# A change to a kernel

A Trainium2 kernel in raw Bass. Each change is traced through the code before it is run; then its result is given, and at the end why.

## The inputs

From the reference program:

~~~python
kernel_name = 'mk_gnn_preln_d2_gnn_r16_4a58ac'
~~~

The reference program's inputs, by name, type and shape:

~~~text
x: float32 [5000, 64]
src: int32 [165000]
dst: int32 [165000]
edge_attr_64: float32 [165000, 64]
edge_weight: float32 [165000]
L0_gnn_encW: float32 [64, 64]
L0_gnn_encb: float32 [64]
L0_gnn_eencW: float32 [64, 64]
L0_gnn_eencb: float32 [64]
L0_gnn_convW1: float32 [4, 64, 128]
L0_gnn_convb1: float32 [4, 128]
L0_gnn_convLnG: float32 [4, 128]
L0_gnn_convLnB: float32 [4, 128]
L0_gnn_convW2: float32 [4, 128, 64]
L0_gnn_convb2: float32 [4, 64]
L0_gnn_t: float32 [4]
L0_gnn_normG: float32 [4, 64]
L0_gnn_normB: float32 [4, 64]
L0_gnn_linW: float32 [64, 64]
L0_gnn_linb: float32 [64]
~~~

## The kernel

This version passes the check below. Parts that the changes do not touch are left out, as marked.

~~~python
from contextlib import ExitStack
import concourse.bass as bass
from concourse import mybir
F32 = mybir.dt.float32
BF16 = mybir.dt.bfloat16
I32 = mybir.dt.int32
ALU = mybir.AluOpType
ACT = mybir.ActivationFunctionType
AX_X = mybir.AxisListType.X
P = 128
N, D, E, L = 5000, 64, 165000, 4
D2 = 2 * D
NT = N // 125
NPAD = P * NT
K = 12
W = P * K
NW = 54
HALF = NW * W
LAST = 4
LW = NW - LAST // 2 + LAST
FULLW = LW - LAST
EPAD = 2 * HALF
GT = 4
NG = K // GT
# ... lines 25 to 35 left out
NC_CHUNK = 5
CT = NT // NC_CHUNK
MC = 10
MT = NT // MC
# ... lines 40 to 43 left out
ROWS = EPAD // W
ROWS_REAL = E // W
assert B_PARTS * K == B_REAL and NPAD == 5120 and CPART * CTILE == FLAT and ZCOLS * P * NW * L == EPAD * D
class Chain:
    def __init__(self, eng, sem, base=0):
        self.eng, self.sem, self.base, self.n = eng, sem, base, 0
    def __call__(self, ins):
        self.n += 1
        ins.then_inc(self.sem, 1)
        self.eng.wait_ge(self.sem, self.base + self.n)
def gnn(nc, x, src, dst, edge_attr, edge_weight, encW, encb, eencW, eencb, W1, b1, lnG, lnB, W2, b2,
# ... lines 55 to 58 left out
    src_tile, wgt_tile, lo_tile, hi_tile = (dram(f"{n}_tile", [EPAD]) for n in ("src", "wgt", "lo", "hi"))
# ... lines 60 to 62 left out
    h_tab = dram("h_tab", [NPAD, D])
# ... lines 64 to 67 left out
    with ExitStack() as whole:
        def sb(name, shape, dt=F32, ctx=whole):
            return ctx.enter_context(nc.sbuf_tensor(name, shape, dt))[tuple([slice(None)] * len(shape))]
        def sem(name):
            return whole.enter_context(nc.semaphore(name))
# ... lines 73 to 76 left out
        last_idx = sb("last_idx", [P, NT], I32)
        first_idx = sb("first_idx", [P, NT], I32)
        win_hot = sb("win_hot", [P, LW])
        patch_i = sb("patch_i", [P, 3], I32)
        cpen = sb("cpen", [1, 1])
        x_acc = sb("x_acc", [P, NT, D])
        xin = sb("xin", [P, NT, D])
        h_cur = sb("h_cur", [P, NT, D])
        W1s = sb("W1s", [D + 1, L, D2])
        W2s = sb("W2s", [D2, L, D])
        lnGs = sb("lnGs", [D2, L])
        lnBs = sb("lnBs", [D2, L])
        ln_eps = sb("ln_eps", [P, 1])
        b2s = sb("b2s", [P, L, D])
        nGs = sb("nGs", [P, L, D])
        nBs = sb("nBs", [P, L, D])
        ts = sb("ts", [P, L])
# ... lines 94 to 99 stand in the diff
        turn = whole.enter_context(nc.psum_tensor("turn", [P, 1024], F32))[:, :]
        ps = [bank[:, i * 512:(i + 1) * 512] for bank, count in ((zl, 3), (rx, 3), (turn, 2)) for i in range(count)]
        with ExitStack() as c:
            dflat_i = sb("dflat_i", [P, FLAT], I32, c)
# ... lines 104 to 108 left out
            row_i = sb("node_row_i", [P, P + 1], I32, c)
            row_t_i = sb("node_col_i", [P, NT], I32, c)
# ... lines 111 to 125 left out
            before = sb("before", [P, NT], F32, c)
# ... lines 127 to 143 left out
            cleared, pool_made, id_made = sem("cleared"), sem("pool_made"), sem("id_made")
            in_dst, in_par, in_x, in_enc, in_bfirst, in_cpen = (
                sem(f"in_{n}") for n in ("dst", "par", "x", "enc", "bfirst", "cpen"))
            out_tabs, out_dst, out_pen, out_h = (
                sem(f"out_{n}") for n in ("tabs", "dst", "pen", "h"))
            dst_f, pen_f, bcnt_ok, bcnt_ps, tiles_ok, cnt_ok = (
                sem(f"has_{n}") for n in ("dstf", "penf", "bcnt", "bcntps", "tiles", "cnt"))
            hots_ok, tiles_ps, end1_ok, prev_ps, before_ps = (
                sem(f"has_{n}") for n in ("hots", "tilesps", "end1", "prevps", "beforeps"))
            xnT_ps, xnT_sb, enc_ps, enc_sb = (
                sem(f"has_{n}") for n in ("xnTps", "xnTsb", "encps", "encsb"))
            g_cleared, norm_v, norm_a, norm_g = (sem(n) for n in ("g_cleared", "norm_v", "norm_a", "norm_g"))
            RG = 5
            in_rows = [sem(f"in_rows{i}") for i in range(RG)]
            set_step = sem("set_step")
            N_CLEAR = 7
            with nc.Block() as block:
# ... lines 161 to 171 stand in the diff
                    sp.wait_ge(pen_f, 1)
                    sp.dma_start(run_pen[0:EPAD].rearrange("(p i) -> p i", i=FLAT), pen[:, :]).then_inc(out_pen, 16)
                    sp.dma_start(run_pen[EPAD:EPAD + 16].unsqueeze(0), pen_end[:, :]).then_inc(out_pen, 16)
                    sp.wait_ge(out_pen, 32)
                    sp.dma_start(cpen_b[:, :], run_pen[HALF:HALF + 1].unsqueeze(0)).then_inc(in_cpen, 16)
                    for k in range(NC_CHUNK):
                        sp.wait_ge(enc_sb, k + 1)
                        sp.dma_start(h_tab.rearrange("(p t) d -> p t d", t=NT)[:, k * CT:(k + 1) * CT, :],
                                     h_cur[:, k * CT:(k + 1) * CT, :]).then_inc(out_h, 16)
                    sp.wait_ge(cleared, N_CLEAR)
                    sp.wait_ge(g_cleared, 1)
                    sp.dma_start(sums[ZROW:ZROW + P, 0:D], ones[:, 0:D]).then_inc(out_tabs, 16)
# ... lines 184 to 189 stand in the diff
                    g.dma_start(b_first_i[:, :], dst[HALF:HALF + 1].partition_broadcast(P)).then_inc(in_bfirst, 16)
                    g.iota(row_i[:, :], [[NT, P + 1]], 0, 0).then_inc(pool_made, 1)
                    g.iota(row_t_i[:, :], [[1, NT]], -NT, 0).then_inc(pool_made, 1)
                    g.iota(node_i[:, :], [[1, NT]], 0, NT).then_inc(pool_made, 1)
                    g.iota(win_i[:, 0:FULLW], [[W, FULLW]], HALF, 0).then_inc(pool_made, 1)
                    g.iota(win_i[:, FULLW:LW + 1], [[W // 2, LAST + 1]], HALF + FULLW * W, 0).then_inc(pool_made, 1)
# ... lines 196 to 208 left out
                                    ALU.mult).then_inc(norm_g, 1)
                    g.wait_ge(tiles_ok, 1)
                    g.wait_ge(out_dst, 32)
# ... lines 212 to 217 stand in the diff
                    for p0, p1 in ((0, 112), (112, N // NT)):
                        a.dma_start(h_cur[p0:p1, :, :].rearrange("p t d -> p (t d)"),
# ... lines 220 to 224 left out
                    a.dma_start(attrW[D:D2, D:D2], eencW).then_inc(in_par, 16)
                    with nc.allow_non_contiguous_dma("columns of parameters, once"):
                        a.dma_start(attrB[0:D, :], eencb.unsqueeze(1)).then_inc(in_par, 16)
                        a.dma_start(attrB[D:D2, :], eencb.unsqueeze(1)).then_inc(in_par, 16)
# ... lines 229 to 235 left out
                    for dest, v in ((nGs, normG), (nBs, normB)):
                        a.dma_start(dest[:, 0:L - 1, :].rearrange("p l d -> p (l d)"),
                                    v[1:L, :].rearrange("l d -> (l d)").partition_broadcast(P)).then_inc(in_par, 16)
                        a.dma_start(dest[:, L - 1, :], v[0, :].partition_broadcast(P)).then_inc(in_par, 16)
# ... lines 240 to 254 left out
                def _(pe):
# ... lines 256 to 295 left out
                def _(v):
# ... lines 297 to 360 left out
                    v.wait_ge(enc_sb, NC_CHUNK)
# ... lines 362 to 370 left out
                    link(v.tensor_tensor(win_hot[:, :], win_le[:, 0:LW], win_le[:, 1:LW + 1], ALU.subtract))
# ... lines 372 to 387 left out
                    link(v.tensor_copy(first_idx[:, :], before[:, :]))
                    link(v.scalar_tensor_tensor(out=cnt_t[:, :], in0=cnt_r[:, :], scalar=-1.0 - ZROW, in1=has[:, :],
# ... lines 390 to 404 stand in the diff
            u = [sb(f"u{i}", [P, W], F32, c) for i in range(2)]
            segmax = sb("segmax", [P, W], F32, c)
# ... lines 407 to 409 left out
            st_all = sb("st_all", [P, 2, 2, K, D2], F32, c)
# ... lines 411 to 413 left out
            wmax = sb("wmax", [P, LW], F32, c)
            wjunk = sb("wjunk", [P, LW], F32, c)
            wmean = sb("wmean", [P, 3, L], F32, c)
            tcur = sb("tcur", [P, 2], F32, c)
            ncur = sb("ncur", [P, 2, D], F32, c)
            lncur = sb("lncur", [D2, 2], F32, c)
            W1c = sb("W1c", [D + 1, D2], F32, c)
            W2c = sb("W2c", [D2, D], F32, c)
            prow = sb("prow", [1, 4, D2], F32, c)
# ... lines 423 to 426 left out
            ptmp = sb("ptmp", [1, 2, D], F32, c)
            pagg = sb("pagg", [1, 2, D], F32, c)
# ... lines 429 to 453 stand in the diff
                sem(n) for n in ("z_ps", "u_ok", "l_ok", "diff_ok", "ex_ok", "max_ok", "sums_ok", "back_ps", "back_sb"))
            dve_step, node_step, centre_step, den_ok, tcur_ok, gather_go = (
                sem(n) for n in ("dve_step", "node_step", "centre_step", "den_ok", "tcur_ok", "gather_go"))
            carry_ok, prow_ps, pold_in, pdiff_ok, pexp_ok, pnew_ok, patched = (
                sem(n) for n in ("carry_ok", "prow_ps", "pold_in", "pdiff_ok", "pexp_ok", "pnew_ok", "patched"))
            hin_ok, hinT_ps, hinT_sb, y_ps, ysum_ok, yroot_ok, y_ok, yT_ps, zT_sb, o_ps = (
                sem(n) for n in ("hin_ok", "hinT_ps", "hinT_sb", "y_ps", "ysum_ok", "yroot_ok", "y_ok", "yT_ps", "zT_sb",
                                 "o_ps"))
            x_ok, xsum_ok, xroot_ok, ha_ok, h_ok, tab_out = (
                sem(n) for n in ("x_ok", "xsum_ok", "xroot_ok", "ha_ok", "h_ok", "tab_out"))
            at_ps, at_sb, heads_zero, load_go = sem("at_ps"), sem("at_sb"), sem("heads_zero"), sem("load_go")
            BU, AU = NG, 2
            idx_last_in, feat_out = sem("idx_last_in"), [sem(f"feat_out{i}") for i in range(2)]
            FT0 = 16
            LAST_LISTS = sum(E - h * HALF - FULLW * W - s * W // 2 > 0 for s in range(LAST) for h in range(2))
            Z0, U0, L0, M0, S0, BP0, BS0, A0, D0 = DEPTH, NG, 2, 2, 2, 2 * BU, BU + 1, 2, 1
            PAIRS = LW // 2
            FULL_PAIRS = FULLW // 2
            XG_LAYER = 32 * GT * FULLW // DEPTH + 32 * GT // 2 * LAST // DEPTH
            dn_in = [xg_in[n // NG][n % NG] for n in range(MC)]
# ... lines 474 to 483 left out
            with nc.Block() as block:
                @block.sync
                def _(sp):
# ... lines 487 to 494 left out
                    def load_penalties(g, w, b):
                        sp.wait_ge(max_ok, g + 1)
                        sp.wait_ge(l_ok, g + 1)
                        sp.sem_inc(load_go, 1)
# ... lines 499 to 510 left out
                    def load_small(g, s, b, first):
                        sp.wait_ge(z_ps, g + 1 - 2 + Z0)
                        at_ = FULLW * W + s * W // 2
                        if first:
                            for h in range(2):
                                kept = min(max(E - h * HALF - at_, 0), W // 2)
                                n, begin = (kept // (K // 2), h * HALF + at_) if kept else (P, 0)
                                piece = slice(begin, begin + n * K // 2)
                                sp.dma_start(ea[b][0:n, h, 0:K // 2, :], edge_attr[piece, :].rearrange("(p k) f -> p k f", k=K // 2)
                                             ).then_inc(ea_in[b], 16)
                        else:
                            sp.dma_start(turned[b][:, :, 0:GC // 2], feat_v[FULLW + s, :, :, 0:GC // 2]).then_inc(ea_in[b], 16)
                        sp.wait_ge(max_ok, g + 1)
                        sp.wait_ge(l_ok, g + 1)
                        sp.sem_inc(load_go, 1)
                        for h in range(2):
# ... lines 527 to 537 stand in the diff
                            for h in range(2):
                                n = min(max(E - h * HALF - at_, 0), W // 2) // (K // 2)
                                if n:
                                    sp.dma_start(idx_last[0:n, s, h, :], src[h * HALF + at_:h * HALF + at_ + n * K // 2]
                                                 .rearrange("(p k) -> p k", k=K // 2)).then_inc(idx_last_in, 16)
                    halves = sums[0:EPAD, :].rearrange("(h x) c -> h x c", h=2)
                    def store_small(g, s, b):
                        sp.wait_ge(back_sb, BU * (g + 1) + BS0)
                        begin = FULLW * W + s * W // 2
                        sp.dma_start(halves[:, begin:begin + W // 2, :].rearrange("h (p k) c -> p h (k c)", k=K // 2),
                                     st[b][:, :, 0:K // 2, :].rearrange("p h k c -> p h (k c)")).then_inc(st_out[b], 16)
# ... lines 549 to 552 left out
                    head_pieces = run_head[0:EPAD, :].rearrange("(g p i) d -> g p (i d)", g=L * NW, p=P)
                    def clear(g):
                        sp.dma_start(head_pieces[g], zeros[:, :]).then_inc(heads_zero, 16)
                    def store_nodes(k):
# ... lines 557 to 578 stand in the diff
                                load(l * LW + 2 * i + 2 + b, 2 * i + 2 + b, b, first)
                                if first:
                                    keep_features(2 * i + b, b)
                                store(l * LW + 2 * i + b, 2 * i + b, b)
                                clear(l * NW + 2 * i + b)
                        for b in range(2):
                            load_small(l * LW + FULLW + b, b, b, first)
                            if first:
                                keep_features(FULLW - 2 + b, b)
                            store(l * LW + FULLW - 2 + b, FULLW - 2 + b, b)
                            clear(l * NW + FULLW - 2 + b)
                        for b in range(2):
                            load_small(l * LW + FULLW + 2 + b, 2 + b, b, first)
                            if first:
                                keep_features(FULLW + b, b, GT // 2)
                            store_small(l * LW + FULLW + b, b, b)
                            clear(l * NW + FULLW + b)
                        for b in range(2):
                            if first:
                                keep_features(FULLW + 2 + b, b, GT // 2)
                            store_small(l * LW + FULLW + 2 + b, 2 + b, b)
                        for b in range(2):
                            sp.wait_ge(st_out[b], 16 * PAIRS * (l + 1) + 32)
                        sp.dma_start(pold.rearrange("p a d -> p (a d)"), sums[bass.ds(last, 1), :]).then_inc(pold_in, 16)
                        sp.dma_start(hrow[:, :], h_tab[bass.ds(split, 1), :]).then_inc(pold_in, 16)
                        sp.wait_ge(pnew_ok, l + 1)
                        sp.dma_start(h_tab[bass.ds(split, 1), :], hnew[:, :]).then_inc(patched, 16)
                        sp.wait_ge(patched, 32 * l + 16)
                        sp.dma_start(h_cur[:, bass.ds(split_t, 1), :], h_tab.rearrange("(p t) d -> p t d", t=NT)
                                     [:, bass.ds(split_t, 1), :]).then_inc(patched, 16)
                        for b in range(2):
                            sp.wait_ge(feat_out[b], 16 * PAIRS + FT0)
                            load((l + 1) * LW + b, b, b, False)
                        for k in range(MC):
                            sp.wait_ge(h_ok, MC * l + k + 1)
                            store_nodes(k)
                    layer(0, True)
                    with sp.Fori(1, L) as l:
                        layer(l, False)
                    sp.wait_ge(tab_out, 16 * MC * L + 16)
                    sp.wait_ge(out_lists, 16 * 5)
                    sp.wait_ge(out_tabs, 16 * (2 + ACCS))
                    sp.wait_ge(heads_zero, 16 * L * NW)
                    for b in range(2):
                        sp.wait_ge(ea_in[b], 32 * PAIRS + 16 * (PAIRS * (L - 1) + 1))
                        sp.wait_ge(rp_in[b], rp_count(L, 0, GT))
                @block.gpsimd
                def _(g_):
                    def window(g, w, l, b, gt=GT, small=None):
                        if small is None:
                            g_.wait_ge(idx_ok, l * FULLW + w + 1)
                            g_.sem_inc(gather_go, 1)
                        for k in range(NG * gt):
                            if k == 0:
                                g_.wait_ge(z_ps, g + 1 - DEPTH + Z0)
                                g_.sem_inc(gather_go, 1)
                            for h in range(2):
# ... lines 636 to 648 stand in the diff
                            g_.wait_ge(st_out[b], 16 * PAIRS * (l + 1) + 32)
                            g_.sem_inc(gather_go, 1)
# ... lines 651 to 656 stand in the diff
                    pe.sem_inc(back_ps, BP0)
                    def forward(g, i, l, b, turn_, place, gt=GT):
                        pe.wait_ge(ea_in[b], ea_count(l, i))
                        first = isinstance(l, int)
                        for gr in range(NG if first else 0):
                            if gr == 0:
                                pe.wait_ge(at_sb, AU * g + A0)
                                pe.wait_ge(back_sb, BU * (g - 1) + BS0)
                            if gr == NG - 1:
                                pe.wait_ge(at_sb, AU * g + 1 + A0)
                            for j in range(gt):
                                for h in range(2):
                                    ins = pe.matmul(ps[6 + gr % 2][h * D:(h + 1) * D, j * P:(j + 1) * P],
                                                    ea[b][:, h, gr * gt + j, :], ident[:, :], start=True, stop=True)
                            if gr:
                                ins.then_inc(at_ps, 1)
                        pe.wait_ge(diff_ok, g + D0)
                        for gr in range(NG):
                            if first:
                                pe.wait_ge(at_sb, AU * g + max(gr, 1) + A0)
                            pe.matmul(ps[gr][:, 0:gt * P], attrW[:, :], (at if first else turned)[b][:, gr, 0:gt * P],
                                      start=True, stop=True)
                            pe.wait_ge(xg_in[place][gr], xg_count(l, turn_, gt, NG * place + gr))
# ... lines 680 to 684 left out
                    def back(g, b, gt=GT):
                        for r in range(2 * BU):
                            gr, s_ = r % NG, r // NG
# ... lines 688 to 699 left out
                    def layer(l):
# ... lines 701 to 714 left out
                        pe.wait_ge(back_sb, BU * (g0 + LW) + BS0)
# ... lines 716 to 719 left out
                        pe.wait_ge(u_ok, NG * (g0 + LW) + U0)
                        pe.wait_ge(patched, 32 * (l + 1))
                        base = MC * l
                        for k in range(MC + 1):
# ... lines 724 to 735 left out
                            if k < MC:
# ... lines 737 to 741 left out
                            if k:
# ... lines 743 to 745 left out
                                for j in range(MT):
                                    ins = pe.matmul(ps[2][:, j * D:(j + 1) * D], zT[:, j * P:(j + 1) * P], W2c[:, :],
                                                    start=True, stop=True)
                                ins.then_inc(o_ps, 1)
                    layer(0)
                    with pe.Fori(1, L) as l:
# ... lines 752 to 758 stand in the diff
                            a.dma_start(dest[r0:r1, :], lst[r0 * W:r1 * W].rearrange("(r i) -> r i", i=W)).then_inc(in_lists, 16)
                        a.dma_start(dest[ROWS_REAL:ROWS, 0:E - whole_rows], lst[whole_rows:E].unsqueeze(0)).then_inc(in_lists, 16)
                    a.sem_inc(u_ok, U0)
                    for b in range(2):
                        a.sem_inc(feat_out[b], FT0)
                    a.sem_inc(at_sb, A0)
                    a.sem_inc(l_ok, L0)
                    a.sem_inc(back_sb, BS0)
                    for b in range(2):
                        a.sem_inc(st_out[b], 32)
                    def logits(g, i, l, b, gt=GT):
                        width = NG * gt * P
                        banks = turn.rearrange("p (g c) -> p g c", g=2)
                        for n, (gr, count) in enumerate(((0, 2), (2, 1)) if isinstance(l, int) else ()):
# ... lines 773 to 776 left out
                            a.activation(at[b][:, gr:gr + count, 0:gt * P], banks[:, 0:count, 0:gt * P], ACT.Copy).then_inc(at_sb, 1)
# ... lines 778 to 788 left out
                    def empty(g, i, l, b, gt=GT):
                        a.wait_ge(st_out[b], 16 * (l * PAIRS + i) + 32)
                        for r in range(2 * BU):
                            gr, s_ = r % NG, r // NG
# ... lines 793 to 803 left out
                    def layer(l):
# ... lines 805 to 862 left out
                def _(v):
                    lists = idx_full.rearrange("p w h k -> p (w h k)")
                    v.wait_ge(idx_full_in, 32)
                    for b in range(DEPTH):
                        v.tensor_copy(idx[b].rearrange("p h k -> p (h k)"), lists[:, b * 2 * K:(b + 1) * 2 * K]).then_inc(idx_ok, 1)
                    v.sem_inc(max_ok, M0)
                    v.sem_inc(ha_ok, 1)
                    v.sem_inc(sums_ok, S0)
                    v.sem_inc(diff_ok, D0)
                    STEPS = 6
                    def next_lists(w, b):
                        v.tensor_copy(idx[b].rearrange("p h k -> p (h k)"), lists[:, bass.ds(w * 2 * K, 2 * K)]).then_inc(idx_ok, 1)
                    def window(g, w, i, l, b, place, width=W):
                        link = Chain(v, dve_step, g * STEPS)
                        v.wait_ge(l_ok, g + 1 + L0)
                        if width == W:
                            next_lists(w + DEPTH, place)
                        link(v.tensor_tensor_scan(rx[:, 0:width], rp[b][:, 0:width], zl[:, 0:width], carry[:, 0:1], ALU.min, ALU.max))
                        v.tensor_tensor_scan(segmax[:, 0:width][:, ::-1], rp[b][:, 1:width + 1][:, ::-1], rx[:, 0:width][:, ::-1], -BIG,
                                             ALU.min, ALU.max).then_inc(max_ok, 1)
                        v.wait_ge(max_ok, g + 1 + M0)
                        v.tensor_scalar(step[:, :], segmax[:, 0:1], carry[:, 0:1], 0.0, ALU.subtract, ALU.max)
                        v.tensor_copy(wmax[:, w:w + 1] if isinstance(w, int) else wmax[:, bass.ds(w, 1)], segmax[:, 0:1])
                        v.tensor_tensor(rx[:, 0:width], segmax[:, 0:width], zl[:, 0:width], ALU.subtract).then_inc(diff_ok, 1)
                        v.wait_ge(diff_ok, g + 1 + D0)
                        link(v.tensor_copy(carry[:, 0:1], segmax[:, width - 1:width]))
                        v.wait_ge(ex_ok, g + 1)
                        link(v.tensor_scalar(start2[:, :], carry[:, 1:3], step[:, :], None, ALU.mult))
                        v.wait_ge(back_ps, BU * (g - 1) + BP0)
                        v.tensor_tensor_scan(den[b][:, 0:width], keep[b][:, 0:width], rx[:, 0:width], start2[:, 0:1],
                                             ALU.mult, ALU.add).then_inc(den_ok, 1)
                        link(v.scalar_tensor_tensor(out=rx[:, 0:width], in0=u[b][:, 0:width], scalar=EPS, in1=rx[:, 0:width],
                                                    op0=ALU.add, op1=ALU.mult))
                        v.tensor_tensor_scan(num[b][:, 0:width], keep[b][:, 0:width], rx[:, 0:width], start2[:, 1:2],
                                             ALU.mult, ALU.add).then_inc(sums_ok, 1)
                        v.wait_ge(sums_ok, g + 1 + S0)
                        link(v.tensor_copy(carry[:, 1:2], den[b][:, width - 1:width]))
# ... lines 900 to 905 stand in the diff
                    for n, (mat, parts, width) in enumerate(((W1s, D + 1, D2), (W2s, D2, D), (b2s, P, D))):
                        mean = wmean[0:parts, n, :]
                        link(v.tensor_reduce(mean, mat[:, :, :], AX_X, ALU.add))
                        link(v.tensor_scalar(mean, mean, 1.0 / width, None, ALU.mult))
                        link(v.tensor_tensor(mat[:, :, :], mat[:, :, :], mean.unsqueeze(2).broadcast_to([parts, L, width]),
                                             ALU.subtract))
                    v.memset(hinT[D:D + 1, :], 1.0)
                    def by_edge(t):
                        return t.rearrange("r (p j) -> r p j", j=K)
                    def by_tile(t):
                        return t.rearrange("r (j p) -> r p j", j=K)
# ... lines 917 to 919 left out
                    link(v.tensor_copy(by_edge(src_t), by_tile(src_i)))
                    v.tensor_copy(by_edge(off_t), by_tile(wgt_n))
                    link(v.tensor_scalar(lo_t[:, :], src_t[:, :], 1.0 / NT, 0.5 / NT - 0.5, ALU.mult, ALU.add))
# ... lines 923 to 925 left out
                    link(v.scalar_tensor_tensor(out=hi_t[:, :], in0=lo_t[:, :], scalar=-float(NT), in1=src_t[:, :],
# ... lines 927 to 934 left out
                        else:
                            ins.then_inc(lists_ok, 1)
# ... lines 937 to 944 stand in the diff
                    v.wait_ge(lin_ok, 1)
                    v.wait_ge(idx_full_in, 16 * 6)
                    with v.Fori(0, L) as l:
# ... lines 948 to 950 left out
                        v.tensor_copy(W1c[:, :], W1s[:, bass.ds(l, 1), :].rearrange("k l m -> k (l m)"))
                        v.tensor_copy(W2c[:, :], W2s[:, bass.ds(l, 1), :].rearrange("k l m -> k (l m)"))
                        v.wait_ge(ha_ok, MC * l + 1)
                        v.tensor_copy(ncur[:, 0:1, :], nGs[:, bass.ds(l, 1), :])
                        v.tensor_copy(ncur[:, 1:2, :], nBs[:, bass.ds(l, 1), :])
                        v.tensor_copy(lncur[:, 0:1], lnGs[:, bass.ds(l, 1)])
                        v.tensor_copy(lncur[:, 1:2], lnBs[:, bass.ds(l, 1)])
                        v.tensor_tensor(x_acc[:, :, :], x_acc[:, :, :], b2s[:, bass.ds(l, 1), :].broadcast_to([P, NT, D]),
                                        ALU.add)
                        link(v.tensor_copy(tcur[:, 0:1], ts[:, bass.ds(l, 1)]))
                        v.tensor_scalar(tcur[:, 1:2], tcur[:, 0:1], EPS, None, ALU.mult).then_inc(tcur_ok, 1)
                        with v.Fori(0, FULLW // DEPTH) as i:
                            for n in range(DEPTH):
                                window(l * LW + DEPTH * i + n, DEPTH * i + n, DEPTH // 2 * i + n // 2, l, n % 2, n)
                        for s in range(LAST):
                            window(l * LW + FULLW + s, FULLW + s, FULL_PAIRS + s // 2, l, s % 2, None, W // 2)
                        v.wait_ge(dve_step, (l + 1) * LW * STEPS)
# ... lines 968 to 972 left out
                        link(v.tensor_tensor(pmax[:, :], prow[:, 0, 0:D], prow[:, 3, D:D2], ALU.max))
                        v.tensor_tensor(pdiff[:, 0, :], pmax[:, :], prow[:, 0, 0:D], ALU.subtract)
                        v.tensor_tensor(pdiff[:, 1, :], pmax[:, :], prow[:, 3, D:D2], ALU.subtract).then_inc(pdiff_ok, 1)
# ... lines 976 to 981 left out
                        link(v.reciprocal(pagg[:, :, :], pair[:, :, 0, :]))
                        link(v.tensor_tensor(pagg[:, :, :], pair[:, :, 1, :], pagg[:, :, :], ALU.mult))
# ... lines 984 to 989 stand in the diff
                                v.wait_ge(dn_in[k], dn_count(l))
                                if k > 1:
                                    v.wait_ge(hinT_ps, base + k - 1)
                                agg = hin[:, k % 2, :, :]
                                link(v.reciprocal(agg, dn[:, cs, 0:D]))
                                v.tensor_tensor(agg, dn[:, cs, D:D2], agg, ALU.mult).then_inc(hin_ok, 1)
                            if 1 < k < MC + 2:
# ... lines 997 to 1000 left out
                            if 0 < k <= MC:
# ... lines 1002 to 1005 left out
                                v.tensor_tensor(y[:, :, :], ps[6 + (k - 1) % 2].rearrange("p (t d) -> p t d", d=D2),
                                                yinv.unsqueeze(2).broadcast_to([P, MT, D2]), ALU.mult).then_inc(y_ok, 1)
# ... lines 1008 to 1020 left out
        with ExitStack() as c:
# ... lines 1022 to 1055 left out
            fclr, ftri, ftrash, fT_ps, fT_sb, fo_ps, fo_ok, f_step, fh_ok, h2_out = (
                sem(f"f_{n}") for n in ("clr", "tri", "trash", "Tps", "Tsb", "ops", "ook", "step", "hok", "h2out"))
            fc_ok, fsum_ok, froot_ok = (sem(f"f_{n}") for n in ("centred", "sum", "root"))
            hd_in, ls_in, run_in = ([sem(f"{n}{i}") for i in range(2)] for n in ("hd_in", "ls_in", "run_in"))
            added = [sem(f"added{i}") for i in range(ACCS)]
            heads_out, hdT_ps, kept_ok, scan_ok, gh_ps, gh_sb = (
                sem(n) for n in ("heads_out", "hdT_ps", "kept_ok", "scan_ok", "gh_ps", "gh_sb"))
            eq_ok, merged_ps, v_sb, tgt_ok, m_step, scat_go, landed = (
                sem(n) for n in ("eq_ok", "merged_ps", "v_sb", "tgt_ok", "m_step", "scat_go", "landed"))
            z_ok, zsum_ps = sem("z_ok"), sem("zsum_ps")
            tab_in, tab_sum, out_ok = [sem("tab_in0"), sem("tab_in1")], sem("tab_sum"), sem("out_ok")
# ... lines 1067 to 1076 left out
            with nc.Block() as block:
                @block.sync
                def _(sp):
# ... lines 1080 to 1085 left out
                    def load_lists(w, b):
                        sp.wait_ge(scan_ok, NG * w - NG + SC0)
                        for h in range(2):
                            sp.dma_start(rp[b][h * D:(h + 1) * D, :], run_pen[bass.ds(h * HALF + w * W, W)]
                                         .partition_broadcast(D)).then_inc(run_in[b], 16)
                        sp.wait_ge(tgt_ok, w + 1)
                        sp.sem_inc(load_go, 1)
                        for h in range(2):
                            piece = bass.ds(h * HALF + w * W, W)
                            for dest, lst in ((sf, src_tile), (wl, wgt_tile), (lol, lo_tile), (hil, hi_tile)):
                                sp.dma_start(dest[b][:, h, :], lst[piece].rearrange("(p k) -> p k", k=K)).then_inc(ls_in[b], 16)
                            sp.dma_start(srcB[b][:, h, :], src_flat[bass.ds(h * HALF + w * W, W)]
                                         .partition_broadcast(P)).then_inc(ls_in[b], 16)
                    for b in range(2):
                        load_lists(b, b)
                    sp.wait_ge(fh_ok, MC)
# ... lines 1102 to 1121 left out
                    sp.dma_start(out.rearrange("(p t) d -> p (t d)", t=NT),
                                 xin[0:N // NT, :, :].rearrange("p t d -> p (t d)")).then_inc(out_ok, 16)
                    sp.wait_ge(out_ok, 16)
                @block.gpsimd
                def _(g_):
                    g_.sem_inc(landed, 1)
                    g_.iota(trash_i[:, :], [[1, 1]], TRASH, 1).then_inc(ftrash, 1)
                    g_.iota(row_i[:, :], [[1, P]], 0, 0).then_inc(ftrash, 1)
                    g_.wait_ge(fclr, 1)
                    g_.affine_select(out=tri[:, :], in_=tri[:, :], compare_op=ALU.is_gt, fill=0.0, base=0,
                                     pattern=[[-1, P]], channel_multiplier=1).then_inc(ftri, 1)
                    for t_ in range(NT):
                        if t_ % MT == 0:
                            g_.wait_ge(fh_ok, t_ // MT + 1)
                        g_.indirect_dma_start(run_head[:, :], bass.IndirectOffsetOnAxis(
                            ap=first_idx[:, t_:t_ + 1], axis=0), h_cur[:, t_, :], None).then_inc(heads_out, 16)
                    def scatter(w, b, first=False):
                        g_.wait_ge(tgt_ok, w + 1 + T0)
                        g_.sem_inc(scat_go, 1)
                        for t_ in range(ST):
                            if t_ % TB == 0:
                                g_.wait_ge(v_sb, NB * w + t_ // TB + 1 + V0)
                                g_.sem_inc(scat_go, 1)
                            i, r = t_ % ACCS, t_ // ACCS
                            if not first or r:
                                g_.wait_ge(added[i], 16 * (WRITES[i] * w + r))
                                g_.sem_inc(landed if t_ == ACCS - 1 else scat_go, 1)
                            elif t_ == ACCS - 1:
                                g_.sem_inc(landed, 1)
# ... lines 1151 to 1159 left out
                def _(pe):
                    pe.sem_inc(merged_ps, MP0)
                    pe.sem_inc(hdT_ps, HP0)
                    pe.sem_inc(gh_ps, GP0)
                    pe.sem_inc(zsum_ps, ZS0)
# ... lines 1165 to 1178 left out
                    pe.wait_ge(fo_ok, MC)
# ... lines 1180 to 1219 left out
                    def window(w, b, nxt, second):
                        for n in range(XT - 1):
                            if n < NB:
                                merge(w, b, n)
                            if n < NG - 1 and nxt is not None:
                                heads_of(w + 1, nxt, 1 - b, n + 1)
                            add_up(w, b, n)
                        if nxt is not None:
                            for g in range(NG):
                                rows_of(w + 1, 1 - b, g)
                        if second is not None:
                            heads_of(w + 2, second, b, 0)
                        add_up(w, b, XT - 1)
# ... lines 1233 to 1243 left out
                def _(a):
                    a.sem_inc(v_sb, V0)
                    a.sem_inc(gh_sb, GS0)
# ... lines 1247 to 1293 left out
                def _(v):
                    v.sem_inc(tgt_ok, T0)
                    v.sem_inc(scan_ok, SC0)
                    v.sem_inc(z_ok, Z0)
# ... lines 1298 to 1378 left out
                    def window(w, i, b, nxt):
                        link = Chain(v, m_step, (w + 1) * MS)
                        for n in range(XT):
                            spread_out(w, b, n)
                            if nxt is None:
                                continue
                            if n < NG:
                                spread(w + 1, 1 - b, n)
                            compare(w + 1, nxt, 1 - b, n, link)
                            if n == NG:
                                hots(w + 1, nxt, 1 - b, link)
                        if nxt is not None:
                            targets(w + 1, 1 - b, link)
                            assert link.n == MS, link.n
# ... lines 1393 to 1411 left out
                    for i in range(ACCS):
                        v.wait_ge(tab_in[i % 2], 16 * (i // 2 + 1))
                        v.tensor_tensor(xin[:, :, :], xin[:, :, :], tabs[i % 2][:, :, :], ALU.add).then_inc(tab_sum, 1)
# ... lines 1415 to 1437 left out
~~~

## The check

Each version is built for the chip and then run in the instruction-level simulator with its race detector on. The run must end, and the outputs must be finite and agree with the reference within bounds. A version can fail by a data race, a semaphore race, a deadlock, NaN or inf, wrong values, a read of memory that it has not written, or a refusal by the build. The simulator fills memory that was never written with NaN and refuses most reads of bytes that still belong to an earlier tile.

## Change 1, to the kernel above

~~~diff
--- before.py
+++ after.py
@@ -94,6 +94,11 @@
         linWs = sb("linWs", [D, D])
         linbs = sb("linbs", [P, D])
         stats = sb("stats", [P, 3, NT])
+        DEPTH = 4
+        idx_full = sb("idx_full", [P, FULLW + DEPTH, 2, K], I32)
+        xg = [sb("xg0", [P, K, 2, D])]
+        xg_in = [[sem(f"xg_in{i}_{gr}") for gr in range(NG)] for i in range(DEPTH)]
+        idx_full_in = sem("idx_full_in")
         zeros = sb("zeros", [P, ZCOLS])
         zl = whole.enter_context(nc.psum_tensor("zl", [P, W], F32))[:, :]
         rx = whole.enter_context(nc.psum_tensor("rx", [P, W], F32))[:, :]
@@ -161,11 +166,17 @@
                 @block.sync
                 def _(sp):
                     real = (P - 1) * FLAT
+                    def load_lists(place, w0, w1):
+                        for h in range(2):
+                            begin = h * HALF + w0 * W
+                            sp.dma_start(idx_full[:, place:place + w1 - w0, h, :], src[begin:begin + (w1 - w0) * W]
+                                         .rearrange("(w p k) -> p w k", p=P, k=K)).then_inc(idx_full_in, 16)
                     sp.wait_ge(cleared, 1)
                     for p0, p1 in ((0, 112), (112, P - 1)):
                         sp.dma_start(dflat_i[p0:p1, :], dst[p0 * FLAT:p1 * FLAT].rearrange("(p i) -> p i", i=FLAT)
                                      ).then_inc(in_dst, 16)
                     sp.dma_start(dflat_i[P - 1:P, 0:FLAT_REAL], dst[real:E].unsqueeze(0)).then_inc(in_dst, 16)
+                    load_lists(0, 0, DEPTH)
                     sp.wait_ge(dst_f, 1)
                     sp.dma_start(dst_tab[0:TILES, :].rearrange("(p j) e -> p (j e)", p=P), dflat[:, :]).then_inc(out_dst, 16)
                     sp.dma_start(dst_tab[TILES:TILES + 1, :], padrow[:, :]).then_inc(out_dst, 16)
@@ -184,6 +195,8 @@
                     sp.dma_start(sums[ZROW:ZROW + P, D:D2], zero[:, 0:D]).then_inc(out_tabs, 16)
                     for a in acc:
                         sp.dma_start(a.rearrange("(p t) d -> p (t d)", p=P), zero[:, :]).then_inc(out_tabs, 16)
+                    load_lists(DEPTH, DEPTH, FULLW)
+                    load_lists(FULLW, 0, DEPTH)
                     sp.wait_ge(out_h, 16 * NC_CHUNK)
                 @block.gpsimd
                 def _(g):
@@ -212,6 +225,12 @@
                     for t in range(NT):
                         g.indirect_dma_start(rows[:, t, :], None, dst_tab[:, :], bass.IndirectOffsetOnAxis(
                             ap=cnt_i[:, t:t + 1], axis=0)).then_inc(in_rows[t * RG // NT], 16)
+                    g.wait_ge(out_h, 16 * NC_CHUNK)
+                    g.wait_ge(idx_full_in, 32)
+                    for t in range(K):
+                        for h in range(2):
+                            g.indirect_dma_start(xg[0][:, t, h, :], None, h_tab[:, :], bass.IndirectOffsetOnAxis(
+                                ap=idx_full[:, 0, h, t:t + 1], axis=0)).then_inc(xg_in[0][t // GT], 16)
                 @block.scalar
                 def _(a):
                     a.wait_ge(cleared, 2)
@@ -390,15 +409,13 @@
                                                 op0=ALU.add, op1=ALU.mult))
                     link(v.tensor_scalar(cnt_t[:, :], cnt_t[:, :], float(ZROW), None, ALU.add))
                     link(v.tensor_copy(last_idx[:, :], cnt_t[:, :]))
-        DEPTH = 4
         with ExitStack() as c:
-            xg = [sb(f"xg{i}", [P, K, 2, D], F32, c) for i in range(DEPTH)]
+            xg += [sb(f"xg{i}", [P, K, 2, D], F32, c) for i in range(1, DEPTH)]
             ea = [sb(f"ea{i}", [P, 2, K, D], F32, c) for i in range(2)]
             at = [sb(f"at{i}", [P, NG, GC], F32, c) for i in range(2)]
             turned = [e.rearrange("p h k d -> p (h k d)").rearrange("p (g c) -> p g c", c=GC) for e in ea]
             idx = [sb(f"idx{i}", [P, 2, K], I32, c) for i in range(DEPTH)]
-            idx_full = sb("idx_full", [P, FULLW + DEPTH, 2, K], I32, c)
-            idx_ok, idx_full_in = sem("idx_ok"), sem("idx_full_in")
+            idx_ok = sem("idx_ok")
             idx_last = sb("idx_last", [P, LAST, 2, K // 2], I32, c)
             rp = [sb(f"rp{i}", [P, W + 1], BF16, c) for i in range(2)]
             keep = [sb(f"keep{i}", [P, W], BF16, c) for i in range(2)]
@@ -429,25 +446,25 @@
             hrow = sb("hrow", [1, D], F32, c)
             hnew = sb("hnew", [1, D], F32, c)
             dn = st_all.rearrange("p b h k c -> p (b h k) c")[:, 0:NT, :]
-            hin = sb("hin", [P, 2, MT, D], F32, c)
+            node_room = sb("node_room", [P, 3 * MT * P], F32, c)
+            hin = node_room[:, 0:MT * P].rearrange("p (n t d) -> p n t d", n=2, d=D)
             hinT = sb("hinT", [D + 1, MT * P], F32, c)
-            y = sb("y", [P, MT, D2], F32, c)
+            y = node_room[:, MT * P:2 * MT * P].rearrange("p (t d) -> p t d", d=D2)
             sqjunk = sb("sqjunk", [P, MT, D2], BF16, c)
             yroot = sb("yroot", [P, 2, MT], F32, c)
             xroot = sb("xroot", [P, 2, MT], F32, c)
             yinv = sb("yinv", [P, MT], F32, c)
             xinv = sb("xinv", [P, MT], F32, c)
-            zT = sb("zT", [D2, MT * P], F32, c)
+            zT = node_room[:, 2 * MT * P:3 * MT * P]
             src_i = segmax[0:ROWS, :].bitcast(I32)
             src_n = den[0][0:ROWS, :]
             wgt_n = den[1][0:ROWS, :]
-            src_t = xin.rearrange("p t d -> p (t d)")[0:ROWS, 0:W]
+            src_t = node_room[0:ROWS, 0:W]
             lo_t = num[0][0:ROWS, :]
             hi_t = num[1][0:ROWS, :]
             off_t = x_acc.rearrange("p t d -> p (t d)")[0:ROWS, 0:W]
             pads_ok, in_lists, list_step, lists_ok, out_lists, fx_in, lin_ok = (
                 sem(n) for n in ("pads_ok", "in_lists", "list_step", "lists_ok", "out_lists", "fx_in", "lin_ok"))
-            xg_in = [[sem(f"xg_in{i}_{gr}") for gr in range(NG)] for i in range(DEPTH)]
             ea_in, rp_in, st_out = (
                 [sem(f"{n}{i}") for i in range(2)] for n in ("ea_in", "rp_in", "st_out"))
             z_ps, u_ok, l_ok, diff_ok, ex_ok, max_ok, sums_ok, back_ps, back_sb = (
@@ -527,11 +544,6 @@
                             begin = h * HALF + at_
                             sp.dma_start(rp[b][h * D:(h + 1) * D, 0:W // 2 + 1], run_pen[begin:begin + W // 2 + 1]
                                          .partition_broadcast(D)).then_inc(rp_in[b], 16)
-                    def load_lists(place, w0, w1):
-                        for h in range(2):
-                            begin = h * HALF + w0 * W
-                            sp.dma_start(idx_full[:, place:place + w1 - w0, h, :], src[begin:begin + (w1 - w0) * W]
-                                         .rearrange("(w p k) -> p w k", p=P, k=K)).then_inc(idx_full_in, 16)
                     def load_small_lists():
                         for s in range(LAST):
                             at_ = FULLW * W + s * W // 2
@@ -557,22 +569,17 @@
                         sp.dma_start(h_tab.rearrange("(p t) d -> p t d", t=NT)[:, k * MT:(k + 1) * MT, :],
                                      h_cur[:, k * MT:(k + 1) * MT, :]).then_inc(tab_out, 16)
                     sp.sem_inc(tab_out, 16)
-                    load_lists(0, 0, DEPTH)
                     load(0, 0, 0, True)
                     load(1, 1, 1, True)
-                    sp.wait_ge(pads_ok, 3)
-                    load_lists(DEPTH, DEPTH, FULLW)
-                    load_lists(FULLW, 0, DEPTH)
+                    sp.wait_ge(pads_ok, 4)
                     load_small_lists()
+                    sp.dma_start(xin[0:N // NT, :, :].rearrange("p t d -> p (t d)"),
+                                 x.rearrange("(p t) d -> p (t d)", t=NT)).then_inc(fx_in, 16)
                     tiled = "(r i) -> r i"
                     sp.wait_ge(lists_ok, 1)
                     for n, (dest, lst) in enumerate(((src_flat, src_n), (src_tile, src_t), (wgt_tile, wgt_n), (lo_tile, lo_t),
                                                      (hi_tile, hi_t))):
                         sp.dma_start(dest.rearrange(tiled, i=W), lst[:, :]).then_inc(out_lists, 16)
-                    sp.wait_ge(out_lists, 16 * 5)
-                    sp.wait_ge(pads_ok, 4)
-                    sp.dma_start(xin[0:N // NT, :, :].rearrange("p t d -> p (t d)"),
-                                 x.rearrange("(p t) d -> p (t d)", t=NT)).then_inc(fx_in, 16)
                     def layer(l, first):
                         with sp.Fori(0, FULL_PAIRS - 1) as i:
                             for b in range(2):
@@ -636,13 +643,16 @@
                                 g_.indirect_dma_start(xg[b][:, k, h, :], None, h_tab[:, :], bass.IndirectOffsetOnAxis(
                                     ap=idx[b][:, h, k:k + 1] if small is None else idx_last[:, small, h, k:k + 1],
                                     axis=0)).then_inc(xg_in[b][k // gt], 16)
-                    with g_.Fori(0, L) as l:
-                        g_.wait_ge(tab_out, 16 * MC * l + 16)
-                        g_.sem_inc(gather_go, 1)
-                        g_.wait_ge(idx_last_in, 16 * LAST_LISTS)
-                        with g_.Fori(0, FULLW // DEPTH) as i:
+                    def layer(l):
+                        if not isinstance(l, int):
+                            g_.wait_ge(tab_out, 16 * MC * l + 16)
+                            g_.sem_inc(gather_go, 1)
+                        for b in range(1 if isinstance(l, int) else 0, DEPTH):
+                            window(l * LW + b, b, l, b)
+                        with g_.Fori(1, FULLW // DEPTH) as i:
                             for b in range(DEPTH):
                                 window(l * LW + DEPTH * i + b, DEPTH * i + b, l, b)
+                        g_.wait_ge(idx_last_in, 16 * LAST_LISTS)
                         for s in range(LAST):
                             window(l * LW + FULLW + s, None, l, s, GT // 2, s)
                         for b in range(2):
@@ -651,6 +661,9 @@
                         for t_ in range(NT):
                             g_.indirect_dma_start(dn[:, t_, :], None, sums[:, :], bass.IndirectOffsetOnAxis(
                                 ap=last_idx[:, t_:t_ + 1], axis=0)).then_inc(dn_in[t_ // MT], 16)
+                    layer(0)
+                    with g_.Fori(1, L) as l:
+                        layer(l)
                 @block.tensor
                 def _(pe):
                     pe.sem_inc(z_ps, Z0)
@@ -752,7 +765,7 @@
                         layer(l)
                 @block.scalar
                 def _(a):
-                    a.wait_ge(pads_ok, 3)
+                    a.wait_ge(pads_ok, 4)
                     whole_rows = ROWS_REAL * W
                     for dest, lst in ((src_i, src), (wgt_n, edge_weight)):
                         for r0, r1 in ((0, 96), (96, ROWS_REAL)):
@@ -900,6 +913,7 @@
                         link(v.tensor_copy(carry[:, 2:3], num[b][:, width - 1:width]))
                     v.memset(src_i[96:ROWS, :], 0).then_inc(pads_ok, 1)
                     v.memset(idx_last[:, :, :, :], 0).then_inc(pads_ok, 1)
+                    v.memset(xin[96:P, :, :], 0.0).then_inc(pads_ok, 1)
                     v.memset(wgt_n[96:ROWS, :], 0.0).then_inc(pads_ok, 1)
                     v.memset(ln_eps[:, :], LN_EPS)
                     link = Chain(v, centre_step)
@@ -937,8 +951,6 @@
                     PER_LAYER = 9 + MC * 4
                     v.wait_ge(lists_ok, 1)
                     v.memset(x_acc[:, :, :], 0.0)
-                    v.wait_ge(out_lists, 16 * 5)
-                    v.memset(xin[96:P, :, :], 0.0).then_inc(pads_ok, 1)
                     v.wait_ge(fx_in, 16)
                     v.tensor_tensor(xin[:, :, :], xin[:, :, :], linbs.unsqueeze(1).broadcast_to([P, NT, D]), ALU.add
                                     ).then_inc(lin_ok, 1)
@@ -984,6 +996,7 @@
                         link(v.tensor_tensor(pagg[:, 0, :], pagg[:, 0, :], pagg[:, 1, :], ALU.subtract))
                         v.tensor_tensor(hnew[:, :], hrow[:, :], pagg[:, 0, :], ALU.add).then_inc(pnew_ok, 1)
                         base = MC * l
+                        v.wait_ge(out_lists, 16 * 5)
                         for k in range(MC + 3):
                             if k < MC:
                                 cs = slice(k * MT, (k + 1) * MT)
~~~

### Trace

1. Hunks in order.
- (a) `idx_full` and `xg[0]` move to the `whole` scope, and the lines of `DEPTH`, `xg_in` and `idx_full_in` move up with them.
- (b) `load_lists` is defined in block one's sync. `load_lists(0, 0, DEPTH)` is issued after the `in_dst` loads, and the two other calls after the `acc` clears.
- (c) gpsimd in block one gains waits on `out_h` (80) and `idx_full_in` (32), then 24 gathers into `xg[0]` on `xg_in[0]`.
- (d) `xg1..3` stay in scope two, as does the line of `idx_ok`. `hin`, `y`, `zT` become slices of `node_room`, and `src_t` moves from `xin` to `node_room`.
- (e) Block two's sync loses its `load_lists` calls, waits `pads_ok` 4, and loads `xin` before the list stores.
- (f) gpsimd's layer 0 is peeled and skips window 0.
- (g) scalar waits `pads_ok` 4, and vector's `xin` memset moves up.
- (h) vector waits `out_lists` 80 before the node loop.

2. Constants: NT=40, K=12, W=1536, HALF=54*1536=82944. LW=54-2+4=56, FULLW=52, NG=3, MT=4. The farthest `load_lists` read is h=1, `load_lists(DEPTH, DEPTH, FULLW)`: 82944+52*1536=162816, below E=165000. Places 4..51 and then 52..55 fit `FULLW + DEPTH`=56. No access goes out of bounds.

3. `node_room` holds 3*4*128=1536 floats. `hin` is [0,512) = 2*4*64, `y` is [512,1024) = 4*128, and `zT` is [1024,1536) on 128 partitions, which equals D2. `src_t` takes 0:1536 on ROWS=108 partitions. The sizes match exactly, and `node_room` equals the three old buffers in bytes.

4. Could a node write hit `src_t` while it is still being stored to `src_tile`? `hin` and `y` are written by vector after `v.wait_ge(out_lists, 16 * 5)`, and five stores give exactly 80, the full total. `zT_sb` marks a write that depends on `yT_ps`, hence on vector's `y_ok`. The new wait covers all three.

5. The `xin` rows: `v.memset(xin[96:P...]).then_inc(pads_ok, 1)` is now one of four memsets, and sync waits `pads_ok` 4 before writing rows 0..124. Vector then waits `fx_in` 16 before the add. `src_t` no longer lives in `xin`, so the removed `out_lists` wait has nothing left to guard there. Scalar's wait for 4 covers `src_i` and `wgt_n` too. Nothing is lost in these moves.

6. Layer 0 on gpsimd: windows 1, 2, 3, then the Fori from 1 to 12, then four small ones. Window 0's increments on `xg_in[0][gr]` come from `xg_in[0][t // GT]`: 4 tiles * 2 * 16 = 128 each, the same as `k // gt` with gt=4. Window 1 waits `idx_ok` 2 and `z_ps` 1+1-4+4=2; `Z0`=4 is preset. The cycle of slots is unchanged. The removed `tab_out` wait of 16 was a token wait, and `h_tab` is covered by `out_h` 80 before the early gathers. Counts agree and no deadlock shows.

7. The waits on `idx_full_in`. Six DMAs now increment it, all issued by sync in block one: D1 and D2 (places 0..3, h=0 and 1), D3 and D4 (places 4..51), D5 and D6 (places 52..55). gpsimd waits `g.wait_ge(idx_full_in, 32)`, then gathers through `idx_full[:, 0, h, t:t + 1]`, bytes written by D1 and D2. Can 32 be reached by anything but D1 and D2?

8. What sync waits for between D2 and D3: `dst_f` 1, `pen_f` 1, `out_pen` 32, `enc_sb` 1..5, `cleared` 7, `g_cleared` 1, plus any in unprinted lines. None of the printed ones is `idx_full_in`. Do any imply that gpsimd has passed its wait? That wait stands last in gpsimd's stream, after 40 row gathers, and nothing after it except the `xg_in[0]` gathers increments a semaphore. Neither `g_cleared` nor the rest can come from beyond it. So sync may issue D3..D6 before gpsimd arrives, and probably does, because gpsimd also waits for all five `out_h` stores, which sync issues before D3.

9. Does one queue order the completions? The Trainium skill's DMA page states completion is not FIFO per issuing engine, and that when two DMAs in flight share a semaphore, a wait for the earlier one can pass on increments from the later one. With D1 at 15 of 16, D2 at 16 and D3 at 1, the count is 32 while a share of D1 has not landed. D1 to D4 spread over all engines, so engines ahead can supply increments for those behind. No line closes this.

10. How the kernel before the change avoided it: vector waited `idx_full_in` 32 first, and its memsets raised `pads_ok` afterwards; sync waited `pads_ok` 3 before `load_lists(DEPTH, DEPTH, FULLW)`. So D3..D6 were issued only after the wait at 32 had passed. The move removes that order. Vector's `v.wait_ge(idx_full_in, 32)` in block two has the same defect: sync ends block one waiting for `out_h` only, so D1..D6 may still be in flight. The full 96 is awaited only later.

11. Space: block one now also holds `idx_full` (56*24*4=5376 B) and `xg0` (12*2*64*4=6144 B), as does scope three. The totals include unprinted buffers and cannot be formed, so a refusal remains a small risk. Scope two is unchanged in size.

12. Weighing: list shapes, gather counts and buffer sharing hold. The open fault is the partial wait at 32 on `idx_full_in`, which increments of D3..D6 can meet. It exists in the program's order whatever the timing, and gpsimd meets it first in block one. A detector should report the ambiguous wait as a semaphore race; the data race on `idx_full[:, 0]` is its consequence. Forecast: failure by a semaphore race.

Verdict before the run: it fails with a semaphore race (chance of passing: 10 in 100).

### Result

The version failed with a data race.

~~~text
RaceCondition: Single-core race (core 0)
WRITE(den0) without proper synchronization with prior op READ(den0) that updates out_lists to 16, but this WRITE only waited on out_lists >= 0. The prior op is SDMA packets on HWDGE queue of SP (qSPDynamicHW) engines 0,1,2,3,4,5,6,7,8,9,10,11 (#40 on engine 0).
Prior Instruction I-734 :  SP DMACopy wait:S[lists_ok]>=1 out=[dt.float32@src_flat_set:[[1536, 108], [1, 1536]]] in=[dt.float32@den0_set:[[1536, 108], [1, 1536]]] queue=qSPDynamicHW mode=Copy oob_is_err=True cce_op=AluOpType.bypass single_packet=False ant_dge_precooked=True  update:S[out_lists]+=16
Current Instruction I-6646 : DVE TensorScalarPtr wait:S[back_ps]>=R[DVE_tmp_6643] out=[dt.float32@den0_set:[[1536, 128], [1, 1536]]] in=[dt.bfloat16@keep0_set:[[1536, 128], [1, 1536]], dt.float32@start2_set:[[2, 128], [1, 1]], dt.float32@rx_set:[[1536, 128], [1, 1536]]] op0=AluOpType.mult reverse0=False op1=AluOpType.add reverse1=False apply_transpose=False is_tensor_scalar_addr=False is_scalar_tensor_tensor=True is_tensor_tensor_scan=True negate_second_output=False  update:S[den_ok]++1
~~~

## Trying a fix

The message pairs SP's store of `den0` into `src_flat`, the first of five that raise `out_lists` by 16, with vector's first scan into `den[b]`. That scan waits on `back_ps` and, for `out_lists`, on 0. `src_n`, `wgt_n`, `lo_t` and `hi_t` are `den[0]`, `den[1]`, `num[0]` and `num[1]`, so four store sources are also window outputs. The change deleted `v.wait_ge(out_lists, 16 * 5)` ahead of the layer loop and put it after the windows, in front of the node loop. That covers only `src_t` in `node_room`. Step 5 looked only at `xin` when it called the deleted wait idle. A repair has to wait for 80 before the first window; placed before the loop, one wait covers all five buffers, so the later one moves there.

~~~diff
--- before.py
+++ after.py
@@ -957,4 +957,5 @@
                     v.wait_ge(lin_ok, 1)
                     v.wait_ge(idx_full_in, 16 * 6)
+                    v.wait_ge(out_lists, 16 * 5)
                     with v.Fori(0, L) as l:
                         link = Chain(v, node_step, l * PER_LAYER)
@@ -997,5 +998,4 @@
                         v.tensor_tensor(hnew[:, :], hrow[:, :], pagg[:, 0, :], ALU.add).then_inc(pnew_ok, 1)
                         base = MC * l
-                        v.wait_ge(out_lists, 16 * 5)
                         for k in range(MC + 3):
                             if k < MC:
~~~

Five stores of 16 make 80, so every source has been read before vector enters a window, and the node writes come later still. SP needs only `pads_ok` 4 and `lists_ok` 1, both raised before the new wait, so no cycle appears; space is unchanged. The remaining risk is `idx_full_in` at 32. SP's full wait on `out_pen` stands between the list loads, and its 128-partition store posts on every engine after the first loads, which likely orders them. Chance of passing: 82 in 100.

The patched version passed the check.

The run confirms that the wait for 80 before the layer loop ends the race; the patched version was not run on a chip. It cures the fault and keeps the change's moves. It stands somewhat earlier than the first `den` scan needs, so "A repair has to wait for 80 before the first window" is stricter than the rule. The forecast's "SP needs only" rests on left-out lines: the body of `load` is not printed. If it calls `load_penalties`, the first two loads also wait for 1 and 2 on `max_ok` and `l_ok`, which the presets `M0` and `L0` meet. The line that makes `pen` is left out too, so its 128 partitions are inferred from the split of `run_pen` by `FLAT` and from the shape of `dflat_i`.

## Why change 1 failed

The deciding rule comes from the code and the message: an engine's write over the source of an SP DMA must be ordered, directly or through other waits, after that DMA's full count or that of a later DMA of the same queue that runs on at least the same engines. Two waits for 80 had protected these buffers: vector's before the `xin` memset, and sync's before the `xin` load that raises `fx_in`. The Trainium skill's DMA page says that only the full count shows completion, so a chip could store scan results as list entries.

The trace in hindsight. Step 5 went wrong: "the removed `out_lists` wait has nothing left to guard there" looks at `xin` alone, although the aliases onto `den` and `num` are printed beside `src_t`, and "Nothing is lost in these moves" is therefore false. Step 4 checked the new wait only for `node_room`.

Steps 9, 10 and 12 also fail: "No line closes this" and "has the same defect" are false, and of "D1..D6 may still be in flight" D1 and D2 are not. Step 7 puts the right question, and step 8 is right that sync may issue D3 before gpsimd arrives. It lists `out_pen` 32 but asks only whether that shows gpsimd's progress, not whether it shows that D1 and D2 have landed.

`sp.wait_ge(out_pen, 32)` needs the full count of a 128-partition store issued after D1 and D2, so all 16 engines post. The Trainium skill's DMA page says that each such increment lands only after every earlier write of that engine. D1 and D2, with their increments, have therefore landed before D3 is issued, and 32 is unambiguous at both waits. The patched version keeps these lines, and the check reported nothing on them.

To carry over. When a change removes a wait for DMA stores or moves it later, on any engine, list every store's source through its aliases and find the first write to each. When a shared DMA semaphore looks ambiguous, check whether the increments that the wait does not count are ordered after the wait or after the increments that it counts, for instance, as here, by a full-count wait on a later all-engine DMA of the same queue.
